# A change to a kernel

A Trainium2 kernel in raw Bass for eight cores. Each change is traced through the code before it is run; then its result is given, and at the end why.

## The inputs

From the reference program:

~~~python
kernel_name = 'mk_adaln_d2_jaxref_r8_92a024'
~~~

The reference program's inputs, by name, type and shape, before any split over the cores:

~~~text
L0_attn_x: float32 [2, 1024, 256]
L0_attn_W_DKV: float32 [256, 64]
L0_attn_b_DKV: float32 [64]
L0_attn_W_DQ: float32 [256, 64]
L0_attn_b_DQ: float32 [64]
L0_attn_W_UK: float32 [64, 256]
L0_attn_b_UK: float32 [256]
L0_attn_W_UV: float32 [64, 256]
L0_attn_b_UV: float32 [256]
L0_attn_W_UQ: float32 [64, 256]
L0_attn_b_UQ: float32 [256]
L0_attn_W_KR: float32 [256, 16]
L0_attn_b_KR: float32 [16]
L0_attn_W_QR: float32 [256, 16]
L0_attn_b_QR: float32 [16]
L0_attn_W_O: float32 [256, 256]
L0_attn_b_O: float32 [256]
L0_ffn_gate_w: float32 [32, 256]
L0_ffn_w_gate: float32 [32, 256, 96]
L0_ffn_w_up: float32 [32, 256, 96]
L0_ffn_w_down: float32 [32, 96, 256]
L0_c: float32 [2, 256]
L0_wmod: float32 [256, 1536]
L1_attn_wq: float32 [256, 256]
L1_attn_bq: float32 [256]
L1_attn_wk: float32 [256, 256]
L1_attn_bk: float32 [256]
L1_attn_wv: float32 [256, 256]
L1_attn_bv: float32 [256]
L1_attn_wo: float32 [256, 256]
L1_attn_bo: float32 [256]
L1_ffn_w_gate: float32 [256, 8]
L1_ffn_w_gate_up: float32 [8, 256, 256]
L1_ffn_w_down: float32 [8, 128, 256]
L1_ffn_w_sh_gate_up: float32 [256, 1024]
L1_ffn_w_sh_down: float32 [512, 256]
L1_c: float32 [2, 256]
L1_wmod: float32 [256, 1536]
~~~

## The kernel

This version passes the check below. Parts that the changes do not touch are left out, as marked.

~~~python
from contextlib import ExitStack
import numpy as np
import concourse.bass as bass
from concourse import mybir
F32 = mybir.dt.float32
I32 = mybir.dt.int32
F16 = mybir.dt.float16
BF16 = mybir.dt.bfloat16
ALU = mybir.AluOpType
ACT = mybir.ActivationFunctionType
AX = mybir.AxisListType
CORES = 8
P = 128
B, S, D = 2, 1024, 256
OWN = B * S // CORES
NT, NO = S // P, OWN // P
CH = 512
NC, CT = S // CH, CH // P
KT = D // P
H, DH = 16, 16
G, HG = 4, 4
LAT = 64
LK = LAT + DH + 1
QK = 2 * DH
# ... lines 25 to 28 left out
NSH = ISH // P
WT = 3 * D
VH = DH + 1
VW = H * VH + 16
KVW = D + 2 * (P + 1)
EPS = 1e-5
ROOT_BITS = 0x5F3759DF - (1 << 22) - (1 << 31)
SHIFT_A, SCALE_A, SHIFT_B, SCALE_B = range(4)
HALVES = 2 * G
STEPS = HALVES * NT
UNITS = CT * HG
MAXIMA = HALVES * UNITS
ROW_AT = 6
AFTER = {15: [("project", 1, 1), ("project", 2, 0)], 18: [("project", 2, 1)],
         31: [("project", 3, 0), ("project", 3, 1)]}
AHEAD = 3
BY_TABLE = 4
BKV_AT, WO_AT, ONES_AT = 7, 12, 9
FIRST, RATE = 7 * HG - 2, 11
PAIRS0, PAIRS1 = NF0 // 2, NF1 // 2 + 1
FREED = [(g + 1) * 2 * HG * S // (4 * WT) for g in range(G)]
def build(nc, a, out):
    with ExitStack() as ctx:
        def sb(name, shape, dt=F32):
            return ctx.enter_context(nc.sbuf_tensor(name, shape, dt))
        def sem(name):
            return ctx.enter_context(nc.semaphore(name))
        psum = ctx.enter_context(nc.psum_tensor("psum", [P, 8 * 512], F32))
        bank = [psum[:, i * 512:(i + 1) * 512] for i in range(8)]
        O_ST = 0
        O_SRCK = O_ST + 2 * G * HG * S * 2
        O_V = O_SRCK + G * 2 * S * 2
        O_CTX = O_V + NT * VW * 4
        O_UP = O_CTX + G * S * 4
        O_W1 = NF0 * 2 * WT * 2
        O_HT = max(O_UP + 2048, O_W1 + (NF1 + 2) * 2 * WT * 2)
        O_XH = O_HT + KT * S * 4
        O_ACT = O_XH + 2 * CT * D * 4
        ARENA = O_ACT + 3 * 2 * CH * 4
        arena = sb("arena", [P, ARENA // 4])
        def part(off, n, dt=F32):
            v = arena[:, off // 4:off // 4 + n * (4 if dt == F32 else 2) // 4]
            return v if dt == F32 else v.bitcast(dt)
# ... lines 72 to 84 left out
        RP = 3 * H
# ... lines 86 to 128 left out
        routing_d = nc.dram_tensor("routing_d", (NC, E0, CH), F32).ap()
# ... lines 130 to 135 left out
        m16 = sb("m16", [P, 2, UNITS], F16)
        mpart = sb("mpart", [P, 2, NC, UNITS], F16)
        prob, rest = sb("prob", [P, CT, E0 + 8]), sb("rest", [P, CT, E0 + 8])
        prob3 = sb("prob3", [P, CT, 3 * E0], BF16)
        sums = sb("sums", [P, NC, 64])
        sparts = sb("sparts", [P, NC, 3, 64], BF16)
        qT = wsel[:, 0:KT * OWN].rearrange("p (k t) -> p k t", k=KT)
        rT = wt_place[0:RP, S // 2:S].bitcast(BF16).rearrange("p (q t) -> p q t", q=2)
        up16 = [z.bitcast(F16).rearrange("p (h n) -> p h n", h=2) for z in (
            part(O_UP, G * P)[0:LK], wt_place[0:LK, S // 2:S // 2 + G * P],
            small[0:LK, c0 + S + 2 * G * P + D:c0 + S + 2 * G * P + 2 * D])]
# ... lines 147 to 165 left out
        def o_tok(n, k):
            return tmpa[:, n * D + k * P:n * D + (k + 1) * P]
        KV_BANK = (4, 5, 2, 3)
        def kv_psum(t0, n):
            b = KV_BANK[t0]
            return psum[:, b * 512:(b + n) * 512].rearrange("p (t n) -> p t n", t=n)
        def kv_tile(n):
            return (kv1 if n // CT else kv0)[:, n % CT]
        def key_pair(k):
            return kv0[:, 2 * k:2 * k + 2, 0:D], hT[:, k, CH:2 * CH].rearrange("p (t d) -> p t d", t=2)
        def key_and_query(g, i, k):
            a16 = arena[i * QK:(i + 1) * QK, :].bitcast(F16)
            key = O_SRCK // 2 + (2 * g + (0, 1, 0)[k]) * S
            apart = O_CTX // 2 + (2 * g + (1, 1, 0)[k]) * S - key
            return a16[:, key:key + 2 * apart].rearrange("p (o n) -> p o n", o=2)[:, :, 0:S]
        def ctx_cols(g, lo, n):
            off = (O_CTX + g * 4 * S) // 4 + lo
            return arena[:, off:off + n]
# ... lines 184 to 188 left out
        ld_mod = [sem(f"ld_mod{l}") for l in range(3)]
        ld_x = [sem(f"ld_x{c}") for c in range(NC)]
        zeros_ready, gps_ready, gate_raw = sem("zeros_ready"), sem("gps_ready"), sem("gate_raw")
        ones_ready = sem("ones_ready")
# ... lines 193 to 197 left out
        ln_var, ln_sd, xh_ready, tr_done, hT_ready, h32_ready, hhi_ready, hlo_ready = (
            sem("ln_var"), sem("ln_sd"), sem("xh_ready"), sem("tr_done"), sem("hT_ready"),
            sem("h32_ready"), sem("hhi_ready"), sem("hlo_ready"))
        latps_ready, lat_ready, lat_hi, lat_lo, up_split, up_ready, hi_done, lowps_ready, lo_done, vps_ready, v_done, pool_init = (
            sem("latps_ready"), sem("lat_ready"), sem("lat_hi"), sem("lat_lo"), sem("up_split"), sem("up_ready"),
            sem("hi_done"), sem("lowps_ready"), sem("lo_done"), sem("vps_ready"), sem("v_done"), sem("pool_init"))
        stack_ld = [sem(f"stack_ld{g}") for g in range(G)]
        max_ready, max_free, m_ready, mps_ready, mT_ready, mrow_ld = (
            sem("max_ready"), sem("max_free"), sem("m_ready"), sem("mps_ready"), sem("mT_ready"), sem("mrow_ld"))
        s_ready, exp_done, pv_done, pv_copied = sem("s_ready"), sem("exp_done"), sem("pv_done"), sem("pv_copied")
        ld_sums, rsum_ready, ld_rT, rb_ready, norm_done, wos_ready, op_ready, x_new = (
            [sem(f"ld_sums{c}") for c in range(NC)], sem("rsum_ready"), [sem(f"ld_rT{c}") for c in range(NC)],
            sem("rb_ready"), sem("norm_done"), sem("wos_ready"), sem("op_ready"), sem("x_new"))
        lg_ready, lgs_ready, e_ready, route_ready, wtr_done, wT_ready = (
# ... lines 212 to 224 left out
        def halves_before(n, c):
            return KT * (piece(n, c) - NC)
        PIECES = ((0, 0), (0, 1), (1, 0), (1, 1), (2, 0), (2, 1), (2, 2), (3, 0))
        def piece(n, c):
            return PIECES.index((n, c))
        def tiles(n, c):
            return CT if n < 2 or (n, c) == (2, 0) else NO
        def first_tile(n, c):
            return CT + NO * (c - 1) if n == 2 and c else CT * c
        def tiles_through(n, c):
            return sum(tiles(*at) for at in PIECES[:piece(n, c) + 1])
        def tr_bank(n, c, k):
            if n == 1:
                return 6 + k if c else 4 + k
            if n == 2:
                return 6 + k
            return 2 * c + k
        def tr_out(n, c, k):
            at = NO * P if (n, c) == (2, 2) else 0
            return bank[tr_bank(n, c, k)][:, at:at + tiles(n, c) * P]
        def score_slot(h, r, i):
            return h * 32 + r * HG + i + (h + 1) + (1 if r > ROW_AT and h < HALVES - 1 else 0)
        def row_slot(h):
            return 0 if h == 0 else (h - 1) * 32 + (ROW_AT + 1) * HG + h
# ... lines 249 to 252 left out
        BEFORE = slots.index(("maximum", UNITS))
        SLOTS_FIRST = slots.index(("maximum", 2 * UNITS)) - BEFORE
        def slots_after(n, i):
            def taken(m):
                first = min(m, FIRST)
                return min(BEFORE + first * SLOTS_FIRST // FIRST + (m - first) * RATE // (5 * HG), len(slots))
            of_step = range(taken(n * HG), taken((n + 1) * HG))
            return {0: of_step[0:1], 3: of_step[1:2], HG: of_step[2:]}.get(i, ())
        def in_step(n):
            return any(slots_after(n, i) for i in range(HG + 1))
        def unit(u):
            kh, rest_ = divmod(u, UNITS // NC)
            return kh, rest_ // 2, rest_ % 2
        SIDE_A, SIDE_B = psum[:, 0:1024], psum[:, 1024:2048]
        def pair(e):
            return psum[:, (4 + 2 * (e % 2)) * 512:(6 + 2 * (e % 2)) * 512]
        LOADS = 3 * HG * 16
# ... lines 270 to 274 left out
        def _(sp):
# ... lines 276 to 288 left out
            def load_stack(g, k):
                for i in range(HG):
                    sp.dma_start(stacks[k * QK:(k + 1) * QK, g, :, i, :],
                                 key_and_query(g, i, k)).then_inc(stack_ld[g], 16)
            def load_sums(c):
                sp.wait_ge(pv_copied, G * (c + 1))
                for g in range(G):
                    sp.dma_start(sums[32 * g:32 * (g + 1), c, :],
                                 ctx_cols(g, c * CH, CH)[DH:P:32, :]).then_inc(ld_sums[c], 16)
            def load_reciprocals(c):
                sp.wait_ge(rsum_ready, c + 1)
                for k in range(3):
                    sp.dma_start(rT[k * H:(k + 1) * H, c, :], sparts[:, c, k, :]).then_inc(ld_rT[c], 16)
# ... lines 302 to 317 left out
            def load_max_row(h):
                q, g = divmod(h, G)
                sp.wait_ge(mT_ready, h + 1)
                sp.dma_start(qst[96:97, g, :, q * CH:(q + 1) * CH], mT).then_inc(mrow_ld, 16)
# ... lines 322 to 329 left out
            def write_routing(c):
                sp.wait_ge(wT_ready, 2 + c)
                sp.dma_start(routing_d[c], wT[c]).then_inc(st_routing, 16)
                sp.wait_ge(st_routing, 16 * (c + 1))
            write_routing(0)
            for tau in range(BY_TABLE, NC * NF0):
                c, j = divmod(tau, NF0)
                if tau == BY_TABLE + AHEAD:
# ... lines 338 to 343 left out
                if tau == NF0 + WO_AT:
                    sp.wait_ge(moe[0]["down_done"], NF0 + W0_BELOW)
                    for dst, s_ in ((wo1[:, :, :], a["wo1"]), (bo1, a["bo1"])):
                        sp.dma_start(dst, s_).then_inc(ld_l1, 16)
                if tau >= BY_TABLE + AHEAD:
                    sp.wait_ge(moe[0]["wgu_done"], tau - AHEAD + 1)
# ... lines 350 to 359 left out
        def _(pool):
# ... lines 361 to 366 left out
            for k in range(3):
                v.tensor_copy(up16[k][:, 0, :], up32[k]).then_inc(up_split, 1)
                pool.wait_ge(up_split, 2 * k + 1)
                v.tensor_tensor(up16[k][:, 1, :], up32[k], up16[k][:, 0, :], ALU.subtract).then_inc(up_split, 1)
            pool.wait_ge(ld_ident, 16)
            v.tensor_scalar(minus16[:, :], ident[:, :], -1.0, None, ALU.mult)
# ... lines 373 to 381 left out
            pool.dma_start(kst[96:97, 0:2, :, :].rearrange("o g i t -> o g (i t)"),
                           a["minus"].bitcast(F16).unsqueeze(0)).then_inc(ld_minus[0], 16)
            pool.wait_ge(latps_ready, 2 * NC)
            pool.dma_start(selB, a["selB"]).then_inc(ld_selB, 16)
            pool.wait_ge(gate_raw, 2)
# ... lines 387 to 406 left out
            def load_pair(n):
                if n < 2:
                    pool.wait_ge(vps_ready, NT)
                    pool.wait_ge(lat_ready, 2 * NC)
                else:
                    pool.wait_ge(w_split, n - 1)
                src = a["w_moe0"][:, n, :] if n < PAIRS0 else a["w_moe1"][:, n - PAIRS0, :]
                pool.dma_start(stage[:, n % 2, :], src).then_inc(ld_stage[n % 2], 16)
# ... lines 415 to 448 left out
        def _(act):
# ... lines 450 to 452 left out
            def modulation(l, kind, k):
                return mod[:, l, 2 * kind + k:2 * kind + k + 1]
            def for_latents(c):
                for k in range(KT):
                    act.wait_ge(tr_done, KT * c + k + 1)
                    nc.scalar.activation(hT[:, k, c * CH:(c + 1) * CH], bank[tr_bank(0, c, k)], ACT.Identity,
                                         bias=modulation(0, SHIFT_A, k),
                                         scale=modulation(0, SCALE_A, k)).then_inc(hT_ready, 1)
            def high_halves(n, c, ks=range(KT)):
                l, kind = n // 2, (SCALE_A, SHIFT_A) if n % 2 == 0 else (SCALE_B, SHIFT_B)
                w, lo = tiles(n, c) * P, first_tile(n, c) * P
                for k in ks:
                    act.wait_ge(tr_done, KT * piece(n, c) + k + 1)
                    if k:
                        act.wait_ge(h32_ready, halves_before(n, c) + k)
                    nc.scalar.activation(hhi[:, k, lo:lo + w], tr_out(n, c, k), ACT.Identity,
                                         bias=modulation(l, kind[1], k),
                                         scale=modulation(l, kind[0], k)).then_inc(hhi_ready, 1)
            def norm_sd(n, c):
                t0 = first_tile(n, c)
                t1 = t0 + tiles(n, c)
                act.wait_ge(ln_var, piece(n, c) + 1)
                nc.scalar.activation(sd[:, t0:t1], mv[:, t0:t1, 1], ACT.Sqrt, bias=eps[:, :]).then_inc(ln_sd, 1)
            def lat_cast(c, s_):
                act.wait_ge(lat_ready, 2 * c + s_ + 1)
                nc.scalar.activation(lat16[:, c, s_, 0, :], lat[:, c, s_, :], ACT.Copy).then_inc(lat_hi, 1)
            norm_sd(0, 0)
            act.wait_ge(mod_ready, 1)
            for_latents(0)
            norm_sd(0, 1)
            lat_cast(0, 0)
            for_latents(1)
            lat_cast(0, 1)
            nc.scalar.activation(red[:, 0, 0:1], eps[:, :], ACT.Exp)
            lat_cast(1, 0)
            lat_cast(1, 1)
            def project_high(ps, g, c):
                for o, dst in enumerate((srcq, srck)):
                    act.wait_ge(up_ready, 2 * (2 * g + c) + o + 1)
                    nc.scalar.activation(dst[:, g, 0, c * CH:(c + 1) * CH], ps[:, o * CH:(o + 1) * CH],
                                         ACT.Copy).then_inc(hi_done, 1)
            def project_low(ps, g, c):
                for o, dst in enumerate((srcq, srck)):
                    act.wait_ge(lowps_ready, 2 * (2 * g + c) + o + 1)
                    nc.scalar.activation(dst[:, g, 1, c * CH:(c + 1) * CH], ps[:, o * CH:(o + 1) * CH],
                                         ACT.Copy).then_inc(lo_done, 1)
            def empty_slot(e):
                kind, *at = slots[e]
                if kind == "project":
                    project_high(pair(e), *at)
            def copy_values(ps, j):
                act.wait_ge(pool_init, 1)
                for t in range(CT):
                    act.wait_ge(vps_ready, CT * j + (2 if t < 2 else 4))
                    vt = vals[:, j * CT + t, 0:H * VH].rearrange("p (h e) -> p h e", h=H)
                    nc.scalar.activation(vt[:, :, 0:DH], ps[:, t * D:(t + 1) * D].rearrange("p (h e) -> p h e", h=H),
                                         ACT.Copy).then_inc(v_done, 1)
            def max_row(h):
                act.wait_ge(mps_ready, h + 1)
                if h:
                    act.wait_ge(mrow_ld, h * 16)
                else:
                    act.wait_ge(latps_ready, 2 * NC)
                nc.scalar.activation(mT, bank[row_slot(h) % 3][0:HG, 0:CH // 2].bitcast(F16),
                                     ACT.Copy).then_inc(mT_ready, 1)
                q, g = divmod(h, G)
                if h < 2:
                    act.wait_ge(mT_ready, h + 1)
                    act.dma_start(qst[96:97, g, :, q * CH:(q + 1) * CH], mT).then_inc(mrow_ld, 16)
            def copy_context(h):
                q, g = divmod(h, G)
                act.wait_ge(pv_done, (h + 1) * NT)
                act.wait_ge(stack_ld[g], LOADS)
                nc.scalar.activation(ctx_cols(g, q * CH, CH), bank[3], ACT.Copy).then_inc(pv_copied, 1)
            def router_exp(n, n_exp, nt):
                act.wait_ge(lgs_ready, n + 1)
                nc.scalar.activation(prob[:, 0:nt, 0:n_exp], prob[:, 0:nt, 0:n_exp], ACT.Exp).then_inc(e_ready, 1)
            def routing_rows(c):
                act.wait_ge(wtr_done, 2 + c)
                if c:
                    act.wait_ge(moe[0]["wb_ready"], BY_TABLE)
                nc.scalar.activation(wT[c], bank[7 if c else 6][0:E0, 0:CH], ACT.Copy).then_inc(wT_ready, 1)
            def router_out(n, n_exp, lo, nt):
                act.wait_ge(wtr_done, 1 if n == 0 else 4)
                if n == 2:
                    act.wait_ge(st_routing, NC * 16)
                nc.scalar.activation(w3T[0:3 * n_exp, lo:lo + nt * P],
                                     bank[7][0:3 * n_exp, 0:nt * P // 2].bitcast(BF16), ACT.Copy).then_inc(wT_ready, 1)
            project_high(SIDE_A, 0, 0)
            project_high(SIDE_B, 0, 1)
            project_low(SIDE_A, 0, 0)
            project_low(SIDE_B, 0, 1)
            copy_values(SIDE_A, 0)
            project_high(SIDE_B, 1, 0)
            copy_values(SIDE_A, 1)
            project_low(SIDE_B, 1, 0)
            act.wait_ge(modps_ready, 2)
            nc.scalar.activation(mod_rows, bank[2][0:3 * 32, :], ACT.Copy).then_inc(row_copied, 1)
            for l in range(2):
                act.wait_ge(gps_ready, l + 1)
                nc.scalar.activation(gate[:, l].rearrange("p a d -> p (a d)"), bank[(3, 1)[l]],
                                     ACT.Copy).then_inc(gate_raw, 1)
            max_row(0)
            for e in range(UNITS, BEFORE):
                empty_slot(e)
            act.wait_ge(lat_lo, 2 * NC)
            for n in range(STEPS):
                h, r = divmod(n, NT)
                if n >= 2:
                    act.wait_ge(pv_done, n - 1)
                for i in range(HG):
                    act.wait_ge(s_ready, n * HG + i + 1)
                    nc.scalar.activation(probs[:, r % 2, i, :], bank[score_slot(h, r, i) % 3], ACT.Exp,
                                         scale=DH ** -0.5).then_inc(exp_done, 1)
                    for e in slots_after(n, i):
                        empty_slot(e)
                    if n == TR0 + 1 and i == 0:
# ... lines 570 to 581 left out
            def key_exp(k):
                keys, place = key_pair(k)
                act.wait_ge(kv_done, 2 * (k + 1))
                nc.scalar.activation(place, keys, ACT.Exp).then_inc(ek_ready, 1)
            def query_features(k):
                act.wait_ge(qps_ready, 1)
                z = bank[7][:, k * OWN:(k + 1) * OWN]
                nc.scalar.activation(qT[:, k, :], z, ACT.Relu, bias=bq[:, k:k + 1])
                nc.scalar.activation(tmpc[:, k, :], z, ACT.Exp, bias=bq[:, k:k + 1]).then_inc(eq_ready, 1)
            def experts(l, nf, n_chunks, w):
                s = moe[l]
                def cast(tau):
                    act.wait_ge(s["wgu_done"], tau + 1)
                    if tau >= 4:
                        act.wait_ge(s["down_done"], tau - 3)
                    nc.scalar.activation(ahi[:, tau % 4, 0:w], wgu[:, tau % 2, 0:w],
                                         ACT.Copy).then_inc(s["hi_ready"], 1)
# ... lines 599 to 630 left out
                cast(n_chunks * nf - 1)
            experts(0, NF0, NC, CH)
            norm_sd(2, 1)
            high_halves(2, 1, (0,))
# ... lines 635 to 655 left out
        def _(pe):
            mm = nc.tensor.matmul
            def modulate(at, n):
                l, m = divmod(n, 8)
                for k in range(KT):
                    ins = mm(at, wmod[:, l, k, m * P:(m + 1) * P], sc[:, k, l:l + 1],
                             start=(k == 0), stop=(k == KT - 1))
                return ins
            def norm_tr(n, c):
                pe.wait_ge(xh_ready, tiles_through(n, c))
                for k in range(KT):
                    for t in range(tiles(n, c)):
                        m = first_tile(n, c) + t
                        ins = nc.tensor.transpose(tr_out(n, c, k)[:, t * P:(t + 1) * P],
                                                  xh[:, m // CT, m % CT, k * P:(k + 1) * P], ident[:, :])
                    ins.then_inc(tr_done, 1)
            def latent(c, s_):
                for k in range(KT):
                    ins = mm(bank[4 + 2 * c + s_][0:LK, :], wd[:, k, s_ * LK:(s_ + 1) * LK],
                             hT[:, k, c * CH:(c + 1) * CH], start=(k == 0), stop=(k == KT - 1))
                ins.then_inc(latps_ready, 1)
            PASSES = ((0, 0), (0, 1), (1, 0))
            def project_half(ps, g, c, s_):
                for o, (hs, hm) in enumerate(PASSES):
                    ins = mm(ps[:, s_ * CH:(s_ + 1) * CH], up16[s_][:, hs, g * P:(g + 1) * P],
                             lat16[:, c, s_, hm, :], start=(o == 0), stop=(o == 2))
                ins.then_inc(up_ready, 1)
            def project(ps, g, c):
                for s_ in range(2):
                    project_half(ps, g, c, s_)
            def project_less_high(ps, g, c):
                for s_, src in enumerate((srcq, srck)):
                    pe.wait_ge(hi_done, 2 * (2 * g + c) + s_ + 1)
                    mm(ps[:, s_ * CH:(s_ + 1) * CH], minus16[:, :], src[:, g, 0, c * CH:(c + 1) * CH], start=False,
                       stop=True, skip_group_check=True).then_inc(lowps_ready, 1)
            def project_values(ps, j, ts):
                for t in ts:
                    for o, (hs, hm) in enumerate(PASSES):
                        ins = mm(ps[:, t * D:(t + 1) * D], lat16[:, j, 1, hs, t * P:(t + 1) * P], up16[2][:, hm, :],
                                 start=(o == 0), stop=(o == 2))
                    ins.then_inc(vps_ready, 1)
            def modulate_rows(k):
                for n in range(3):
                    l, o = divmod(n + 1, 2)
                    ins = mm(bank[2][32 * n:32 * n + 32, :], scb[:, k, l, 0:32],
                             wmod[:, l, k, o * 2 * D:(o + 1) * 2 * D], start=(k == 0), stop=(k == KT - 1))
                if k == KT - 1:
                    ins.then_inc(modps_ready, 1)
            def modulate_gate(l, k):
                ins = mm(bank[(3, 1)[l]], scb[:, k, l, :], wmod[:, l, k, 4 * D:6 * D], start=(k == 0),
                         stop=(k == KT - 1))
                if k == KT - 1:
                    ins.then_inc(gps_ready, 1)
            def maximum(ps, m):
                h, u = divmod(m, UNITS)
                (q, g), (kh, t, j) = divmod(h, G), unit(u)
                if u % (UNITS // NC) == 0 and q == 0:
                    pe.wait_ge(hi_done, 4 * g + 2 * (kh + 1))
                for o in range(2):
                    rows = slice((2 * j + o) * QK, (2 * j + o + 1) * QK)
                    ins = mm(ps[:, o * CH:(o + 1) * CH], srcq[rows, g, 0, q * CH + t * P:q * CH + (t + 1) * P],
                             srck[rows, g, 0, kh * CH:(kh + 1) * CH], start=True, stop=True)
                ins.then_inc(max_ready, 1)
            def fill_slot(e):
                if e >= 2:
                    kind, *at = slots[e - 2]
                    if kind == "project":
                        pe.wait_ge(lo_done, 2 * (2 * at[0] + at[1] + 1))
                    else:
                        pe.wait_ge(max_free, at[0] + 1)
                kind, *at = slots[e]
                if kind == "project":
                    project(pair(e), *at)
                else:
                    maximum(pair(e), *at)
            def keep_clock(operand, b, n):
                for _ in range(n):
                    mm(bank[b], operand[:, 0:P], operand[:, 0:CH], start=True, stop=True)
            pe.wait_ge(zeros_ready, 1)
            keep_clock(hhi[:, 0, :], 7, 26)
            pe.wait_ge(sc_ready, 1)
            pe.wait_ge(ld_mod[0], 16)
            for m in range(4):
                ins = modulate(bank[6][:, m:m + 1], m)
            ins.then_inc(modps_ready, 1)
            pe.wait_ge(ld_ident, 16)
            norm_tr(0, 0)
            keep_clock(hhi[:, 0, :], 7, 6)
            pe.wait_ge(ld_wd, 16)
            pe.wait_ge(hT_ready, KT)
            latent(0, 0)
            norm_tr(0, 1)
            latent(0, 1)
            pe.wait_ge(hT_ready, KT * NC)
            for s_ in range(2):
                latent(1, s_)
            def free_slot(slot):
                if slot < 3:
                    return
                old = slot - 3
                rows = [h for h in range(HALVES) if row_slot(h) <= old]
                if row_slot(rows[-1]) == old:
                    pe.wait_ge(mT_ready, len(rows))
                else:
                    pe.wait_ge(exp_done, old + 1 - len(rows))
            def max_transposes(h):
                slot = row_slot(h)
                free_slot(slot)
                pe.wait_ge(m_ready, h + 1)
                for t in range(CT):
                    ins = nc.tensor.transpose(bank[slot % 3][0:HG, t * P // 2:(t + 1) * P // 2].bitcast(F16),
                                              m16[:, h % 2, t * HG:(t + 1) * HG], id16[:, :])
                ins.then_inc(mps_ready, 1)
            def score(h, r, i):
                q, g = divmod(h, G)
                slot = score_slot(h, r, i)
                free_slot(slot)
                if r == 0 and i == 0:
                    if q == 0:
                        pe.wait_ge(stack_ld[g], LOADS)
                    pe.wait_ge(mrow_ld, 16 * (h + 1))
                mm(bank[slot % 3], kst[0:97, g, i, r * P:(r + 1) * P], qst[0:97, g, i, q * CH:(q + 1) * CH],
                   start=True, stop=True).then_inc(s_ready, 1)
# ... lines 779 to 781 left out
                pe.wait_ge(exp_done, HG * (n + 1))
                if n == 0:
                    pe.wait_ge(v_done, NT)
                if r == 0 and h:
                    pe.wait_ge(pv_copied, h)
                for i in range(HG):
                    c = (g * HG + i) * VH
                    ins = mm(bank[3][32 * i:32 * i + 32, :], vals[:, r, c:c + 32], probs[:, r % 2, i, :],
                             start=(r == 0), stop=(r == NT - 1))
                ins.then_inc(pv_done, 1)
            def spread(c, g, b):
                mm(bank[b], selB[:, g * P:(g + 1) * P], rT[:, c, :], start=True, stop=True).then_inc(rb_ready, 1)
            def out_proj(n, b):
                for g in range(G):
                    ins = mm(bank[b][:, 0:D], ctx_cols(g, n * P, P), wos[:, g, :], start=(g == 0), stop=(g == G - 1))
                ins.then_inc(op_ready, 1)
            def logits(n, c, gw, n_exp, b, part=0, parts=1):
                pe.wait_ge(h32_ready, halves_before(n, c) + KT)
                per = tiles(n, c) // parts
                for t in range(part * per, (part + 1) * per):
                    m = first_tile(n, c) + t
                    for k in range(KT):
                        ins = mm(bank[b][:, t * n_exp:(t + 1) * n_exp], hT[:, k, m * P:(m + 1) * P], gw[:, k, :],
                                 start=(k == 0), stop=(k == KT - 1))
                if part == parts - 1:
                    ins.then_inc(lg_ready, 1)
            pe.wait_ge(up_split, 6)
            pe.wait_ge(lat_lo, 2)
            project(SIDE_A, 0, 0)
            pe.wait_ge(lat_lo, 2 * NC - 1)
            project_half(SIDE_B, 0, 1, 0)
            pe.wait_ge(lat_lo, 2 * NC)
            project_half(SIDE_B, 0, 1, 1)
            for m in range(UNITS):
                fill_slot(m)
                if m == 1:
                    pe.wait_ge(const_ready, 1)
                    project_less_high(SIDE_A, 0, 0)
                    project_less_high(SIDE_B, 0, 1)
                if m == 2:
                    pe.wait_ge(lo_done, 2)
                    project_values(SIDE_A, 0, (0, 1))
                if m == 3:
                    project_values(SIDE_A, 0, (2, 3))
                if m in (4, 5):
                    pe.wait_ge(lo_done, 4)
                    project_half(SIDE_B, 1, 0, m - 4)
                if m == 6:
                    pe.wait_ge(v_done, CT)
                    project_values(SIDE_A, 1, (0, 1))
                if m == 7:
                    project_values(SIDE_A, 1, (2, 3))
                if m == 8:
                    project_less_high(SIDE_B, 1, 0)
                if m in (9, 10):
                    if m == 9:
                        pe.wait_ge(lo_done, 6)
                        pe.wait_ge(scb_ready, 1)
                        pe.wait_ge(ld_mod[1], 16)
                        pe.wait_ge(ld_mod[2], 16)
                    modulate_rows(m - 9)
                if m == 11:
                    keep_clock(up16[0][:, 0, :], 3, 2)
                if m in (12, 13):
                    modulate_gate(0, m - 12)
                if m in (14, 15):
                    pe.wait_ge(v_done, NT)
                    modulate_gate(1, m - 14)
            max_transposes(0)
            for e in range(UNITS, BEFORE):
                fill_slot(e)
            pe.wait_ge(gate_raw, 2)
            keep_clock(up16[0][:, 0, :], 3, 3)
            def router(n, n_exp, nt):
                pe.wait_ge(route_ready, n + 1)
                for t in range(nt):
                    ins = nc.tensor.transpose(bank[7][0:3 * n_exp, t * P // 2:(t + 1) * P // 2].bitcast(BF16),
                                              prob3[:, t, 0:3 * n_exp], idb16[:, :])
                ins.then_inc(wtr_done, 1)
            def router_rows(c):
                pe.wait_ge(route_ready, c + 1)
                for t in range(CT):
                    ins = nc.tensor.transpose(bank[7 if c else 6][0:E0, t * P:(t + 1) * P], prob[:, t, 0:E0],
                                              ident[:, :])
                ins.then_inc(wtr_done, 1)
            for n in range(STEPS):
                h, r = divmod(n, NT)
                if n == 0:
                    pe.wait_ge(ld_minus[0], 16)
                if n == 2 * NT:
                    pe.wait_ge(ld_minus[1], 16)
                for i in range(HG):
                    score(h, r, i)
                    if n == 0:
                        keep_clock(up16[0][:, 0, :], 3, 2)
                    for e in slots_after(n, i):
                        fill_slot(e)
# ... lines 879 to 907 left out
            def biases(b):
                mm(bank[b], ident[:, :], bkv[:, :], start=True, stop=False)
            def keys_values(n, b):
                for o, (k, wh, h) in enumerate(terms1):
                    ins = mm(bank[b], h[:, k, n * P:(n + 1) * P], W1[:, NF1 + k, wh, 0:2 * D],
                             start=(n < CT and o == 0), stop=(o == len(terms1) - 1))
                ins.then_inc(kvps_ready, 1)
            def queries(b):
                for m in range(KT):
                    for o, (k, wh, h) in enumerate(terms1):
                        ins = mm(bank[b][:, m * OWN:(m + 1) * OWN],
                                 W1[:, NF1 + k, wh, 2 * D + m * P:2 * D + (m + 1) * P],
                                 h[:, k, 0:OWN], start=(o == 0), stop=(o == len(terms1) - 1))
                ins.then_inc(qps_ready, 1)
            def keys_values_sum(n0, n1):
                for n in range(n0, n1):
                    for hh in range(2):
                        o = D + hh * (P + 1)
                        ins = mm(bank[hh][:, 0:P + 1], kv_tile(n)[:, hh * P:(hh + 1) * P], kv_tile(n)[:, o:o + P + 1],
                                 start=(n == 0), stop=(n == NT - 1))
                        if n == NT - 1:
                            ins.then_inc(kvb_ps, 1)
            def experts(l, W, nf, n_chunks, w):
# ... lines 931 to 997 left out
                def next_layer(j):
# ... lines 999 to 1001 left out
                    if 0 <= n < CT:
                        if n == 0:
                            pe.wait_ge(hlo_ready, KT * (NC + 1))
                            pe.wait_ge(w_split, PAIRS0 + PAIRS1)
                        if n >= 2:
# ... lines 1007 to 1039 left out
            pe.wait_ge(exp_done, STEPS * HG)
            experts(0, W0, NF0, NC, CH)
            pe.wait_ge(ld_bkv, 16)
            pe.wait_ge(moe[0]["a_ready"], NC * NF0)
            for t in range(CT):
                biases(KV_BANK[t])
            pe.wait_ge(q_ready, KT)
            norm_tr(2, 1)
            pe.wait_ge(moe[0]["y_read"], NC * CT // 2)
            pe.wait_ge(k_ready, 2)
            keys_values_sum(0, CT)
# ... lines 1051 to 1057 left out
            for done, (n0, n1) in enumerate(((CT, CT + 2), (CT + 2, CT + 3), (CT + 3, CT + 4))):
                pe.wait_ge(k_ready, 2 + done + 1)
                keys_values_sum(n0, n1)
                if done == 0:
                    keep_clock(W1[:, 0, 0, :], 6, 3)
            for hh in range(2):
                pe.wait_ge(kvb_ready, hh + 1)
# ... lines 1065 to 1075 left out
            for n in range(NO):
# ... lines 1077 to 1080 left out
                ins.then_inc(op_ready, 1)
            keep_clock(W1[:, 0, 0, :], 2, 12)
            norm_tr(3, 0)
            pe.wait_ge(x_new, 2 * NT + NO)
# ... lines 1085 to 1087 left out
        def _(dve):
            v = nc.vector
            own = [0]
            def step(ins):
                own[0] += 1
                ins.then_inc(dve_self, 1)
                dve.wait_ge(dve_self, own[0])
            v.memset(hhi[:, 0, :], 0.0).then_inc(zeros_ready, 1)
            step(v.memset(eps[:, :], EPS))
            def stats(n, c):
                t0 = first_tile(n, c)
                t1 = t0 + tiles(n, c)
                for t in range(t0, t1):
                    ins = v.bn_stats(st6[:, t, :], x[:, t, :])
                step(ins)
                for t in range(t0, t1):
                    ins = v.bn_aggr(mv[:, t, :], st6[:, t, :])
                ins.then_inc(ln_var, 1)
                if (n, c) == (1, 0):
                    dve.wait_ge(ln_var, piece(n, c) + 1)
            def inverse_root(cols):
                half, y, t = sd[:, cols], rs[:, cols], st6[:, cols, 0]
                step(v.tensor_scalar(half, mv[:, cols, 1], EPS, 0.5, ALU.add, ALU.mult))
                step(v.tensor_scalar(y.bitcast(I32), half.bitcast(I32), -0.5, float(ROOT_BITS), ALU.mult, ALU.add))
                for _ in range(3):
                    step(v.tensor_tensor(t, y, y, ALU.mult))
                    step(v.tensor_tensor(t, t, half, ALU.mult))
                    step(v.scalar_tensor_tensor(y, t, 1.5, y, ALU.subtract, ALU.mult))
            def xhat(n, c):
                t0 = first_tile(n, c)
                cols = slice(t0, t0 + tiles(n, c))
                if (n, c) == (1, 0):
                    inverse_root(cols)
                else:
                    dve.wait_ge(ln_sd, piece(n, c) + 1 - (1 if n else 0))
                    step(v.reciprocal(rs[:, cols], sd[:, cols]))
                for m in range(t0, t0 + tiles(n, c)):
                    v.tensor_scalar(xh[:, m // CT, m % CT, :], x[:, m, :], mv[:, m, 0:1], rs[:, m:m + 1], ALU.subtract,
                                    ALU.mult).then_inc(xh_ready, 1)
            def one_more(n0, n1):
                cols = mod[:, :, :].rearrange("p l m -> p (l m)")[:, 4 * n0:4 * n1]
                scale = cols.rearrange("p (n s k) -> p n s k", s=2, k=KT)[:, :, 1, :]
                v.tensor_scalar(scale, scale, 1.0, None, ALU.add).then_inc(mod_ready, 1)
            def latent(c, s_):
                dve.wait_ge(latps_ready, 2 * c + s_ + 1)
                v.scalar_tensor_tensor(lat[:, c, s_, :], bank[4 + 2 * c + s_][0:LK, :], b81[0:LK, s_:s_ + 1],
                                       pe81[:, c * CH:(c + 1) * CH], ALU.add, ALU.mult).then_inc(lat_ready, 1)
            def latent_low(c, s_):
                dve.wait_ge(lat_hi, 2 * c + s_ + 1)
                v.tensor_tensor(lat16[:, c, s_, 1, :], lat[:, c, s_, :], lat16[:, c, s_, 0, :],
                                ALU.subtract).then_inc(lat_lo, 1)
            def empty_slot(e):
                kind, *at = slots[e]
                ps = pair(e)
                if kind == "project":
                    g, c = at
                    cols = slice(c * CH, (c + 1) * CH)
                    for o, dst in enumerate((srcq, srck)):
                        dve.wait_ge(hi_done, 2 * (2 * g + c) + o + 1)
                        v.tensor_tensor(dst[:, g, 1, cols], ps[:, o * CH:(o + 1) * CH], dst[:, g, 0, cols],
                                        ALU.subtract).then_inc(lo_done, 1)
                elif kind == "maximum":
                    h, u = divmod(at[0], UNITS)
                    kh, t, j = unit(u)
                    dve.wait_ge(max_ready, at[0] + 1)
                    if u == 0 and h >= 2:
                        dve.wait_ge(mps_ready, h - 1)
                    v.tensor_reduce(mpart[:, h % 2, kh, t * HG + 2 * j:t * HG + 2 * j + 2],
                                    ps.rearrange("p (o s) -> p o s", o=2), AX.X, ALU.max).then_inc(max_free, 1)
                    if u == UNITS - 1:
                        dve.wait_ge(max_free, UNITS * (h + 1))
                        v.tensor_tensor(m16[:, h % 2, :], mpart[:, h % 2, 0, :], mpart[:, h % 2, 1, :],
                                        ALU.max).then_inc(m_ready, 1)
            def reciprocal_part(c, o):
                r, pt = sums[:, c, :], sparts[:, c]
                k, rest_of_k = divmod(o - 1, 2)
                if o == 0:
                    dve.wait_ge(ld_sums[c], 16 * G)
                    step(v.reciprocal(r, r))
                elif rest_of_k:
                    step(v.tensor_tensor(r, r, pt[:, k, :], ALU.subtract))
                elif k < 2:
                    step(v.tensor_copy(pt[:, k, :], r))
                else:
                    v.tensor_copy(pt[:, k, :], r).then_inc(rsum_ready, 1)
            dve.wait_ge(ld_x[0], 16)
            stats(0, 0)
            xhat(0, 0)
            dve.wait_ge(modps_ready, 1)
            step(v.tensor_copy(mod[:, 0, 0:4], bank[6][:, 0:4]))
            one_more(0, 1)
            dve.wait_ge(ld_x[1], 16)
            stats(0, 1)
            xhat(0, 1)
            dve.wait_ge(ld_pe, 2 * 16)
            for s_ in range(2):
                latent(0, s_)
                latent_low(0, s_)
            for s_ in range(2):
                latent(1, s_)
            for s_ in range(2):
                latent_low(1, s_)
            for e in range(len(slots)):
                empty_slot(e)
                if slots[e][0] == "maximum" and RECIP_AT <= slots[e][1] < RECIP_AT + 6:
                    reciprocal_part(0, slots[e][1] - RECIP_AT)
                if slots[e] == ("maximum", UNITS - 1):
                    dve.wait_ge(ld_modcols, 3 * 16)
                    one_more(1, 4)
            def normalise(c, g, b):
                dve.wait_ge(rb_ready, c * G + g + 1)
                z = ctx_cols(g, c * CH, CH)
                v.tensor_tensor(z, bank[b], z, ALU.mult).then_inc(norm_done, 1)
            def residual(n, b):
                dve.wait_ge(op_ready, n + 1)
                v.tensor_tensor(x[:, n, :], bank[b][:, 0:D], x[:, n, :], ALU.add).then_inc(x_new, 1)
            def modulated(n, c):
                l, kind = n // 2, (SCALE_A, SHIFT_A) if n % 2 == 0 else (SCALE_B, SHIFT_B)
                w, lo = tiles(n, c) * P, first_tile(n, c) * P
                for o, k in enumerate((1, 0)):
                    dve.wait_ge(tr_done, KT * piece(n, c) + k + 1)
                    if o:
                        dve.wait_ge(hhi_ready, halves_before(n, c) + o)
                    scale, shift = (mod[:, l, 2 * i + k:2 * i + k + 1] for i in kind)
                    v.tensor_scalar(hT[:, k, lo:lo + w], tr_out(n, c, k), scale, shift, ALU.mult,
                                    ALU.add).then_inc(h32_ready, 1)
            def low_halves(n, c):
                lo = first_tile(n, c) * P
                cols = slice(lo, lo + tiles(n, c) * P)
                dve.wait_ge(h32_ready, halves_before(n, c) + KT)
                for k in range(KT):
                    dve.wait_ge(hhi_ready, halves_before(n, c) + k + 1)
                    v.tensor_tensor(hlo[:, k, cols], hT[:, k, cols], hhi[:, k, cols],
                                    ALU.subtract).then_inc(hlo_ready, 1)
            def over(row, n_exp, nt):
                return red[:, row, 0:nt].unsqueeze(2).to_broadcast([P, nt, n_exp])
            def router_logits(n, n_exp, nt, b):
                lg = bank[b][:, 0:nt * n_exp].rearrange("p (t e) -> p t e", t=nt)
                dve.wait_ge(lg_ready, n + 1)
                step(v.tensor_reduce(red[:, 0, 0:nt], lg, AX.X, ALU.max))
                v.tensor_tensor(prob[:, 0:nt, 0:n_exp], lg, over(0, n_exp, nt), ALU.subtract).then_inc(lgs_ready, 1)
            def router_largest(n, n_exp, top_k, nt):
                pr, rst = prob[:, 0:nt, 0:n_exp], rest[:, 0:nt, 0:n_exp]
                dve.wait_ge(e_ready, n + 1)
                if n < NC:
                    step(v.tensor_reduce(red[:, 1, 0:nt], pr, AX.X, ALU.add))
                    step(v.tensor_scalar(red[:, 1, 0:nt], red[:, 1, 0:nt], 1e-9, None, ALU.mult))
# ... lines 1235 to 1247 left out
            def router_weights(n, n_exp, nt):
                pr = prob[:, 0:nt, 0:n_exp]
                step(v.tensor_reduce(red[:, 0, 0:nt], pr, AX.X, ALU.add))
                if n < NC:
                    step(v.tensor_tensor(red[:, 0, 0:nt], red[:, 0, 0:nt], red[:, 1, 0:nt], ALU.max))
                step(v.reciprocal(red[:, 1, 0:nt], red[:, 0, 0:nt]))
# ... lines 1254 to 1268 left out
            def keys_values(n, b):
                dve.wait_ge(ld_bkv, 16)
                dve.wait_ge(kvps_ready, n + 1)
                v.tensor_tensor(kv_tile(n)[:, 0:D], bank[b][:, 0:D], bkv[:, 0:D], ALU.add)
                dst = kv_tile(n)[:, D:KVW].rearrange("p (h e) -> p h e", h=2)[:, :, 0:P]
                v.tensor_tensor(dst, bank[b][:, D:2 * D].rearrange("p (h e) -> p h e", h=2),
                                bkv[:, D:2 * D].rearrange("p (h e) -> p h e", h=2), ALU.add).then_inc(kv_done, 1)
            def key_features(k):
                keys, place = key_pair(k)
                dve.wait_ge(ek_ready, k + 1)
                step(v.tensor_scalar(place, place, 1.0, None, ALU.min))
                v.scalar_tensor_tensor(keys, keys, 0.0, place, ALU.max, ALU.add).then_inc(k_ready, 1)
            def query_features(k):
                dve.wait_ge(eq_ready, k + 1)
                v.scalar_tensor_tensor(qT[:, k, :], tmpc[:, k, :], 1.0, qT[:, k, :], ALU.min,
                                       ALU.add).then_inc(q_ready, 1)
# ... lines 1285 to 1287 left out
                def low(tau):
                    dve.wait_ge(s["hi_ready"], tau + 1)
                    v.tensor_tensor(alo[:, tau % 4, 0:w], wgu[:, tau % 2, 0:w], ahi[:, tau % 4, 0:w],
                                    ALU.subtract).then_inc(s["a_ready"], 1)
# ... lines 1292 to 1294 left out
                    def gated(k):
                        g2 = gate[:, l, 1, :].unsqueeze(1).to_broadcast([P, 2, D])
                        v.tensor_tensor(through[:, k, :].rearrange("p (t d) -> p t d", t=2),
                                        bank[k].rearrange("p (t d) -> p t d", t=2), g2,
                                        ALU.mult).then_inc(s["y_read"], 1)
                    def added(k):
                        xc = x[:, c * ct + 2 * k:c * ct + 2 * k + 2, :]
                        v.tensor_tensor(xc, through[:, k, :].rearrange("p (t d) -> p t d", t=2), xc,
                                        ALU.add).then_inc(x_new, 2)
# ... lines 1304 to 1321 left out
                def gate_first_chunk():
                    dve.wait_ge(s["down_done"], nf)
                    for k in range(ct // 2):
                        g2 = gate[:, 0, 1, :].unsqueeze(1).to_broadcast([P, 2, D])
                        v.tensor_tensor(gated0[:, k, :].rearrange("p (t d) -> p t d", t=2),
                                        bank[k].rearrange("p (t d) -> p t d", t=2), g2,
                                        ALU.mult).then_inc(s["y_read"], 1)
                def add_first_chunk(k):
                    dve.wait_ge(s["y_read"], ct // 2)
                    xc = x[:, 2 * k:2 * k + 2, :]
                    v.tensor_tensor(xc, gated0[:, k, :].rearrange("p (t d) -> p t d", t=2), xc,
                                    ALU.add).then_inc(x_new, 2)
# ... lines 1334 to 1429 left out
            router_weights(0, E0, CT)
            experts(0, NF0, NC, CH)
            modulated(2, 1)
            low_halves(2, 1)
# ... lines 1434 to 1476 left out
def constants():
    h_of = np.arange(P) // DH
    head = np.tile(np.arange(H), 3)
# ... lines 1480 to 1496 left out
def rotary():
    rope = np.arange(S, dtype=np.float32)[:, None] * np.exp(
        np.arange(0, DH, 2, dtype=np.float32) * np.float32(-np.log(10000.0) / DH))
    pe81 = np.ones((LK, S), np.float32)
    pe81[LAT:LAT + DH:2] = np.sin(rope).T
    pe81[LAT + 1:LAT + DH:2] = np.cos(rope).T
    return pe81
def ktiles(w):
    return w.reshape(-1, P, w.shape[1]).transpose(1, 0, 2)
# ... lines 1506 to 1518 left out
    def up(w, b):
        u = np.zeros((LK, H, QK), np.float32)
        u[0:LAT, :, 0:DH] = w.reshape(LAT, H, DH)
        u[LAT:LAT + DH, :, DH:] = np.eye(DH, dtype=np.float32)[:, None, :]
        u[LK - 1, :, 0:DH] = b.reshape(H, DH)
        return u.reshape(LK, H * QK)
# ... lines 1525 to 1532 left out
    def moe(g, u, dn):
        n = g.shape[1] // P
        w = np.empty((P, n, WT), np.float32)
        w[:, :, 0:D] = g.reshape(KT, P, n, P).transpose(1, 2, 0, 3).reshape(P, n, D)
        w[:, :, D:2 * D] = u.reshape(KT, P, n, P).transpose(1, 2, 0, 3).reshape(P, n, D)
        w[:, :, 2 * D:] = dn.reshape(n, P, D).transpose(1, 0, 2)
        return w.reshape(P, n // 2, 2 * WT)
# ... lines 1540 to 1553 left out
def layout_core(f, core):
    b, own = divmod(core, CORES // B)
    d = {
        "x": np.roll(f["L0_attn_x"][b], -own * OWN, 0),
        "pe81": np.roll(rotary(), -own * OWN, 1),
        "cT": ktiles(np.stack([f["L0_c"][b], f["L1_c"][b]], 1)).reshape(P, KT * 2),
    }
    return {k: np.ascontiguousarray(v) for k, v in d.items()}
def kernel(**inputs):
# ... lines 1563 to 1568 left out
    aps = {k: nc.dram_tensor(f"in_{k}", v.shape, F32, kind="ExternalInput").ap() for k, v in cores[0].items()}
    out = nc.dram_tensor("out", (OWN, D), F32, kind="ExternalOutput").ap()
# ... lines 1571 to 1575 left out
~~~

## The check

Each version is built for the chip and then run in the instruction-level simulator with its race detector on. The run must end, and the outputs must be finite and agree with the reference within bounds. A version can fail by a data race, a semaphore race, a deadlock, NaN or inf, wrong values, a read of memory that it has not written, or a refusal by the build. The simulator fills memory that was never written with NaN and refuses most reads of bytes that still belong to an earlier tile. The race detector takes semaphore waits and drains, with what follows from them, as order. Queue order serves between TensorE's matmuls and transposes, except in the row-tile case below; on another engine it does not order a compute instruction's write after an earlier compute instruction's read, whatever the distance. It also counts as data races, when nothing orders them, two engines on one PSUM bank and 32-partition quadrant, reads included; two matmuls from different row tiles of one tiling mode into one bank and quadrant; and two Pool instructions in which different Q7 cores both read or both write the same 16 partitions, the cores being counted from each operand's start partition. A wait on an engine's compute instruction covers its earlier compute instructions. Most reads of SBUF or PSUM bytes last written under another tensor's name are refused, padding included.

## Change 1, to the kernel above

~~~diff
--- before.py
+++ after.py
@@ -485,7 +485,6 @@
             lat_cast(0, 1)
             nc.scalar.activation(red[:, 0, 0:1], eps[:, :], ACT.Exp)
             lat_cast(1, 0)
-            lat_cast(1, 1)
             def project_high(ps, g, c):
                 for o, dst in enumerate((srcq, srck)):
                     act.wait_ge(up_ready, 2 * (2 * g + c) + o + 1)
@@ -539,8 +538,9 @@
                 nc.scalar.activation(w3T[0:3 * n_exp, lo:lo + nt * P],
                                      bank[7][0:3 * n_exp, 0:nt * P // 2].bitcast(BF16), ACT.Copy).then_inc(wT_ready, 1)
             project_high(SIDE_A, 0, 0)
+            lat_cast(1, 1)
+            project_low(SIDE_A, 0, 0)
             project_high(SIDE_B, 0, 1)
-            project_low(SIDE_A, 0, 0)
             project_low(SIDE_B, 0, 1)
             copy_values(SIDE_A, 0)
             project_high(SIDE_B, 1, 0)
@@ -747,8 +747,11 @@
             norm_tr(0, 1)
             latent(0, 1)
             pe.wait_ge(hT_ready, KT * NC)
-            for s_ in range(2):
-                latent(1, s_)
+            latent(1, 0)
+            pe.wait_ge(up_split, 6)
+            pe.wait_ge(lat_lo, 2)
+            project(SIDE_A, 0, 0)
+            latent(1, 1)
             def free_slot(slot):
                 if slot < 3:
                     return
@@ -805,43 +808,40 @@
                                  start=(k == 0), stop=(k == KT - 1))
                 if part == parts - 1:
                     ins.then_inc(lg_ready, 1)
-            pe.wait_ge(up_split, 6)
-            pe.wait_ge(lat_lo, 2)
-            project(SIDE_A, 0, 0)
-            pe.wait_ge(lat_lo, 2 * NC - 1)
-            project_half(SIDE_B, 0, 1, 0)
-            pe.wait_ge(lat_lo, 2 * NC)
-            project_half(SIDE_B, 0, 1, 1)
             for m in range(UNITS):
                 fill_slot(m)
-                if m == 1:
+                if m == 0:
+                    pe.wait_ge(lat_lo, 2 * NC - 1)
+                    project_half(SIDE_B, 0, 1, 0)
                     pe.wait_ge(const_ready, 1)
                     project_less_high(SIDE_A, 0, 0)
+                if m == 1:
+                    pe.wait_ge(lat_lo, 2 * NC)
+                    project_half(SIDE_B, 0, 1, 1)
+                if m == 2:
                     project_less_high(SIDE_B, 0, 1)
-                if m == 2:
+                if m == 3:
                     pe.wait_ge(lo_done, 2)
                     project_values(SIDE_A, 0, (0, 1))
-                if m == 3:
+                if m == 4:
                     project_values(SIDE_A, 0, (2, 3))
-                if m in (4, 5):
+                if m in (5, 6):
                     pe.wait_ge(lo_done, 4)
-                    project_half(SIDE_B, 1, 0, m - 4)
-                if m == 6:
+                    project_half(SIDE_B, 1, 0, m - 5)
+                if m == 7:
                     pe.wait_ge(v_done, CT)
                     project_values(SIDE_A, 1, (0, 1))
-                if m == 7:
+                if m == 8:
                     project_values(SIDE_A, 1, (2, 3))
-                if m == 8:
+                if m == 9:
                     project_less_high(SIDE_B, 1, 0)
-                if m in (9, 10):
-                    if m == 9:
+                if m in (10, 11):
+                    if m == 10:
                         pe.wait_ge(lo_done, 6)
                         pe.wait_ge(scb_ready, 1)
                         pe.wait_ge(ld_mod[1], 16)
                         pe.wait_ge(ld_mod[2], 16)
-                    modulate_rows(m - 9)
-                if m == 11:
-                    keep_clock(up16[0][:, 0, :], 3, 2)
+                    modulate_rows(m - 10)
                 if m in (12, 13):
                     modulate_gate(0, m - 12)
                 if m in (14, 15):
@@ -1183,12 +1183,13 @@
             for s_ in range(2):
                 latent(0, s_)
                 latent_low(0, s_)
-            for s_ in range(2):
-                latent(1, s_)
-            for s_ in range(2):
-                latent_low(1, s_)
+            latent(1, 0)
+            latent_low(1, 0)
+            latent(1, 1)
             for e in range(len(slots)):
                 empty_slot(e)
+                if e == 0:
+                    latent_low(1, 1)
                 if slots[e][0] == "maximum" and RECIP_AT <= slots[e][1] < RECIP_AT + 6:
                     reciprocal_part(0, slots[e][1] - RECIP_AT)
                 if slots[e] == ("maximum", UNITS - 1):
~~~

### Trace

1. The hunks in order:
- ACT, first: `lat_cast(1, 1)` (reads `lat`, writes `lat16`, increments `lat_hi`) leaves the run before the projections.
- ACT, second: the order becomes `project_high(SIDE_A)`, `lat_cast(1, 1)`, `project_low(SIDE_A)`, `project_high(SIDE_B)`, `project_low(SIDE_B)`. It touches banks 0 to 3, `hi_done` and `lo_done`.
- PE, first: `latent(1, 0)` (bank 6), the waits on `up_split` and `lat_lo` 2, `project(SIDE_A, 0, 0)` (banks 0, 1), then `latent(1, 1)` (bank 7).
- PE, second: the waits on `lat_lo` 3 and 4 and the halves of SIDE_B move into the `for m in range(UNITS)` loop. The later work shifts by one m, and the two clock-keeping matmuls at m = 11 go.
- DVE: the order becomes `latent(1, 0)`, `latent_low(1, 0)`, `latent(1, 1)`, with `latent_low(1, 1)` after `empty_slot(0)`.

2. ACT order and counts. `project_high(SIDE_A, 0, 0)` waits `up_ready` 1 and 2 and raises `hi_done` to 2. `lat_cast(1, 1)` waits `lat_ready` 4 and raises `lat_hi` to 4. `project_low(SIDE_A)` waits `lowps_ready` 1 and 2. `project_high(SIDE_B)` waits `up_ready` 3 and 4 and gives `hi_done` 4. PE issues `project_less_high` for A at m = 0 and for B at m = 2, so `lowps_ready` counts 1, 2, then 3, 4. The counts agree with the formula `2 * (2 * g + c) + s_ + 1`.

3. Is there a cycle at the start? PE waits `lat_lo` 2, which DVE reaches after `latent(0, *)`; that needs `latps_ready` 1 and 2, already issued. PE then issues `project(SIDE_A)` and `latent(1, 1)`, so `latps_ready` is 4. `fill_slot(0)` waits `hi_done` 2, and ACT needs only `lat_cast(1, 0)` (`lat_ready` 3) and `up_ready` 2 before it. PE next waits `lat_lo` 3, which DVE reaches after `latent(1, 0)` and `latent_low(1, 0)`. At m = 1 PE waits `lat_lo` 4; DVE needs `max_ready` 1 (from `fill_slot(0)`) and `lat_hi` 4, which ACT gives without waiting for SIDE_B. No cycle appears.

4. Banks of `project(SIDE_A, 0, 0)` at its earlier place. Banks 0 to 3 held the transposes (`2 * c + k`), read by ACT in `for_latents`. `pe.wait_ge(hT_ready, KT * NC)` waits for all four reads. Bank 6, written by `latent(1, 0)`, held the modulation columns read by DVE before `mod_ready`. ACT waits `mod_ready` before `for_latents(0)`, so the same `hT_ready` wait covers that read.

5. Slot 0 uses `pair(0)`, banks 4 and 5. DVE reads them in `latent(0, 0)` and `latent(0, 1)`. PE's `lat_lo` 2 comes from `latent_low(0, 1)`, issued after both, and a wait on an engine's compute instruction covers its earlier compute instructions. Slot 0 is ordered.

6. Slot 1 uses `pair(1)`: `psum[:, 6 * 512:8 * 512]`, banks 6 and 7. `maximum(pair(1), 1)` writes bank 6 with o = 0 and bank 7 with o = 1, 128 partitions each. Earlier readers are DVE `latent(1, 0)` on bank 6 and `latent(1, 1)` on bank 7, the latter on partitions 0 to 80. Which PE wait covers them?
- Before the change, `pe.wait_ge(lat_lo, 2 * NC)` stood ahead of the loop, and `lat_lo` 4 followed both reads.
- Now PE passes `hi_done` 2 in slot 0, then `lat_lo` 3, then `const_ready` 1, then `hi_done` 1 and 2 in `project_less_high(SIDE_A)`. Next it enters m = 1, where `fill_slot(1)` precedes `pe.wait_ge(lat_lo, 2 * NC)`.
- For e = 1 the test `if e >= 2` fails, so no `max_free` wait. In `maximum`, u = 1 and `u % 8` is 1, so no `hi_done` wait.

7. Does `lat_lo` 3 reach the bank 7 read? DVE issues `latent(1, 0)`, `latent_low(1, 0)`, `latent(1, 1)`. The third increment of `lat_lo` belongs to `latent_low(1, 0)`, ahead of `latent(1, 1)`. It covers the bank 6 read and not the bank 7 read.

8. Could another chain cover it? `hi_done` 2 is raised by `project_high(SIDE_A)`, which follows `lat_cast(1, 0)`; that waited `lat_ready` 3 only. The ACT instruction that waits `lat_ready` 4 now comes after it. `up_ready` and `latps_ready` are PE's own and say nothing of DVE's read. The increment of `const_ready` lies in an omitted line; its name and use (the constant `minus16`) do not indicate order after `latent(1, 1)`, and the first printed Pool wait on `lat_ready` 4 is in `load_pair`. On the printed lines nothing orders the read.

9. What follows: PE's write of bank 7 in slot 1 and DVE's `scalar_tensor_tensor` read of `bank[7][0:LK, :]` touch the same bytes in the same bank and quadrants 0 to 2, unordered. The Trainium skill's PSUM page says that two engines on one bank and quadrant at once raise `PSUM_COLLISION`, and the hardware does not arbitrate. The detector counts both this and the write after an unordered read. In practice DVE runs `latent(1, 1)` soon after `latent_low(1, 0)`, so the values may well be right, but the order is missing on every schedule.

10. Remaining shifts.
- m = 2 waits `max_free` 1 in the slot, then `hi_done` 3 and 4.
- m = 3 and 4 write values into banks 0 and 1 after `lo_done` 2, which is ACT's `project_low(SIDE_A)`.
- m = 5 and 6 write SIDE_B after `lo_done` 4.
- m = 7 waits `v_done` 4; ACT's `copy_values(SIDE_A, 0)` needs `vps_ready` 4 from m = 4.
- m = 8 takes u = 8 and waits `hi_done` 4, already due.
- m = 9 waits `hi_done` 5 and 6, raised after `up_ready` 6 from m = 6.
- m = 10 waits `lo_done` 6 before bank 2 is overwritten. `modulate_rows` runs k = 0 and 1 at m = 10 and 11, the gate 0 halves at 12 and 13 on bank 3.

These agree.

11. Are the partial sums kept? Between `project(SIDE_A)` and `project_less_high(SIDE_A)` (`start=False`) the PE writes banks 7, 4, 5 and 2 only. For B, slots 1 and 2 write banks 6, 7, 4 and 5, and A's correction goes to banks 0 and 1. No `start=True` reaches the open banks, so the accumulation holds.

12. Weighing: counts, progress and sums hold. The one fault is bank 7 in `fill_slot(1)`, whose covering wait, `lat_lo` 4, now stands after it, while the earlier wait of 3 stops one DVE instruction short. The only reservation is the unseen `const_ready` increment. The forecast is a data race reported on PSUM bank 7 between the TensorE write of slot 1 and the VectorE read in `latent(1, 1)`.

Verdict before the run: it fails with a data race (chance of passing: 7 in 100).

### Result

The version failed with a data race.

~~~text
PsumBankConflict: PSUM bank conflict (core 0): DVE READ(psum) and the earlier PE WRITE(psum) both use PSUM bank 7, partitions 0-31, and nothing orders them: the earlier instruction is PE instruction #79 and engine DVE is only synchronized with PE instructions through #70.
Prior Instruction I-1937 :  PE Matmult out=[dt.float32@psum_set+3584:[[4096, 128], [1, 512]]] in=[dt.float16@arena_set+7012352:[[72704, 32], [1, 512]], dt.float16@arena_set+7026176:[[72704, 32], [1, 128]]] start_tensor_calc=True stop_tensor_calc=True tile_size=(32, 128) tile_position=(96, 0)  update:S[max_ready]++1
Current Instruction I-5268 : DVE TensorScalarPtr wait:S[latps_ready]>=4 out=[dt.float32@shared_set+1536:[[4096, 81], [1, 512]]] in=[dt.float32@psum_set+3584:[[4096, 81], [1, 512]], dt.float32@b81_set+1:[[2, 81], [1, 1]], dt.float32@stage_set+836:[[3072, 81], [1, 512]]] op0=AluOpType.add reverse0=False op1=AluOpType.mult reverse1=False apply_transpose=False is_tensor_scalar_addr=False is_scalar_tensor_tensor=True is_tensor_tensor_scan=False negate_second_output=False  update:S[lat_ready]++1
~~~

## Trying a fix

Steps 6 and 7 found it: PE #79 is the o = 1 matmul of `fill_slot(1)` on bank 7, and the DVE instruction waiting `latps_ready` 4 is `latent(1, 1)`. A repair can have `lat_ready` 4, raised by that very read, awaited before slot 1; restoring `lat_lo` 4 would undo the overlap.

~~~diff
--- before.py
+++ after.py
@@ -816,4 +816,5 @@
                     pe.wait_ge(const_ready, 1)
                     project_less_high(SIDE_A, 0, 0)
+                    pe.wait_ge(lat_ready, 2 * NC)
                 if m == 1:
                     pe.wait_ge(lat_lo, 2 * NC)
~~~

The fourth `lat_ready` increment completes the bank 7 read, and no printed line raises that semaphore further. DVE reaches it after `lat_hi` 3 and `latps_ready` 4, neither of which depends on work behind the new wait, so no cycle arises. Slot 0 and the correction of SIDE_A are issued before it. The remaining risk is a later hazard hidden by this one, such as an omitted buffer sharing bytes with `lat` or `lat16`; it seems small. Chance of passing: 88 in 100.

The patched version passed the check.

The run confirms that `lat_ready` 4 orders the reads of banks 6 and 7 before slot 1, and no further fault showed; the patched version was not run on a chip. It cures the fault. The try says that restoring `lat_lo` 4 would undo the overlap. At its old place ahead of the loop, with the changed DVE order kept, that wait would deadlock: DVE raises the fourth `lat_lo` only after `empty_slot(0)`, which waits for `max_ready` 1 from slot 0. TensorE gives up starting slot 1 before `latent(1, 1)` has finished, while `latent_low(1, 1)` may still overlap that slot. Issuing `latent_low(1, 0)` after `latent(1, 1)` on DVE would be another place, untested.

## Why change 1 failed

The rule is in the message and in the Trainium skill's PSUM page: two engines on one bank and quadrant need an order, and the hardware does not arbitrate. Before the change, `pe.wait_ge(lat_lo, 2 * NC)` ahead of the loop gave it, since both `latent_low(1, 0)` and `latent_low(1, 1)` followed both reads. A chip could suffer a collision or wrong latents if DVE lags; not run.

The trace in hindsight. The forecast was right. Steps 6 to 8 decided it, and they hold.

Step 9's guess that the values may well be right was not tested, and the message, which lists the PE write as the earlier instruction, lends it no support. Step 1 is too broad in "The later work shifts by one m": the `modulate_gate` calls stay at m = 12 to 15, as step 10 has it for gate 0.

Step 8 leaned on the left-out `const_ready` increment; the failing run settles that it gives no order. The patched version bears out step 10's counts and step 11's sums in the simulator.

To carry over. When work is moved ahead of a wait in a PE stream, list every PSUM read which that wait covered, and check that for each read of the banks about to be rewritten, the lower count left in front, or some other wait before the rewrite, comes from that read itself or from something ordered after it.
